# Filler matmuls on the tensor engine that keep its clock up during waits, from the end of attention to the expert phase

A Trainium2 kernel in raw Bass, reviewed for correctness before it was run.

## The reference

~~~python
import numpy as np
import jax
import jax.numpy as jnp
def _softmax(x, axis=-1):
    return jax.nn.softmax(x, axis=axis)
def _gelu(x):
    return jax.nn.gelu(x, approximate=True)
def _silu(x):
    return jax.nn.silu(x)
def _sigmoid(x):
    return jax.nn.sigmoid(x)
def _layernorm(x, axis=-1, eps=1e-05):
    m = jnp.mean(x, axis=axis, keepdims=True)
    v = jnp.var(x, axis=axis, keepdims=True)
    return (x - m) / jnp.sqrt(v + eps)
def _scatter_add(tgt, idx, src, axis=0):
    return tgt.at[idx].add(src)
def _segment_sum(src, seg, n):
    return jax.ops.segment_sum(src, seg, n)
kernel_name = 'mk_decoder_preln_d1_seqx_r8_1b7959'
def setup_inputs(seed: int=0):
    np.random.seed(seed)
    _w = jnp.asarray
    def _rec_inputs():
        import jax
        import jax.numpy as jnp
        _rk = jax.random.key(seed)
        x = -0.0003929 + 0.9999 * jax.random.normal(jax.random.fold_in(_rk, 1), (128, 64, 128), jnp.float32)
        _lenS = 64 - jax.random.randint(jax.random.fold_in(_rk, 7), (128,), 0, max(1, 64 // 4) + 1, jnp.int32)
        _lenS2 = 64 - jax.random.randint(jax.random.fold_in(_rk, 8), (128,), 0, max(1, 64 // 4) + 1, jnp.int32)
        _ctx_1024P = jax.random.normal(jax.random.fold_in(_rk, 11), (128, 16, 128), jnp.float32)
        _ctx_1024c = jax.random.dirichlet(jax.random.fold_in(_rk, 511), 0.3 * jnp.ones((16,), jnp.float32), (128, 64))
        _ctx_1024t = jnp.einsum('bsk,bkd->bsd', _ctx_1024c, _ctx_1024P)
        _ctx_1024t = _ctx_1024t * jax.lax.rsqrt(jnp.mean(jnp.square(_ctx_1024t)) + 1e-12) * 0.953939
        ctx_1024 = 2.81802e-05 + 1.00001 * (_ctx_1024t + 0.3 * jax.random.normal(jax.random.fold_in(_rk, 611), (128, 64, 128), jnp.float32))
        return (x, ctx_1024)
    x, ctx_1024 = _rec_inputs()
    def _L0_attn_setup():
        import jax, jax.numpy as jnp
        import numpy as np
        B, T, E, H = (2, 512, 128, 16)
        D = E // H
        EPS = 1e-06
        def _feature_map(x):
            return jnp.where(x > 0, x + 1.0, jnp.exp(x))
        key = jax.random.key(seed)
        ks = jax.random.split(key, 9)
        s = 1.0 / np.sqrt(E)
        return {'x': jax.random.normal(ks[0], (B, T, E), dtype=jnp.float32), 'wq': jax.random.uniform(ks[1], (E, E), jnp.float32, -s, s), 'bq': jax.random.uniform(ks[2], (E,), jnp.float32, -s, s), 'wk': jax.random.uniform(ks[3], (E, E), jnp.float32, -s, s), 'bk': jax.random.uniform(ks[4], (E,), jnp.float32, -s, s), 'wv': jax.random.uniform(ks[5], (E, E), jnp.float32, -s, s), 'bv': jax.random.uniform(ks[6], (E,), jnp.float32, -s, s), 'wo': jax.random.uniform(ks[7], (E, E), jnp.float32, -s, s), 'bo': jax.random.uniform(ks[8], (E,), jnp.float32, -s, s)}
    _L0_attn_all = _L0_attn_setup()
    _L0_attn_in = {k: v for k, v in _L0_attn_all.items() if k in ('wq', 'bq', 'wk', 'bk', 'wv', 'bv', 'wo', 'bo')}
    del _L0_attn_all
    def _L0_xattn_setup():
        import jax, jax.numpy as jnp
        import numpy as np
        import math
        B, L, D, H = (8, 256, 128, 16)
        E = D // H
        FACTOR = 1
        TOP_K = int(FACTOR * math.log(L))
        key = jax.random.key(seed)
        ks = jax.random.split(key, 11)
        s = 1.0 / math.sqrt(D)
        f32 = jnp.float32
        return {'queries': jax.random.normal(ks[0], (B, L, D), f32), 'keys': jax.random.normal(ks[1], (B, L, D), f32), 'values': jax.random.normal(ks[2], (B, L, D), f32), 'Wq': jax.random.normal(ks[3], (D, D), f32) * s, 'bq': jax.random.normal(ks[4], (D,), f32) * 0.01, 'Wk': jax.random.normal(ks[5], (D, D), f32) * s, 'bk': jax.random.normal(ks[6], (D,), f32) * 0.01, 'Wv': jax.random.normal(ks[7], (D, D), f32) * s, 'bv': jax.random.normal(ks[8], (D,), f32) * 0.01, 'Wo': jax.random.normal(ks[9], (D, D), f32) * s, 'bo': jax.random.normal(ks[10], (D,), f32) * 0.01}
    _L0_xattn_all = _L0_xattn_setup()
    _L0_xattn_in = {k: v for k, v in _L0_xattn_all.items() if k in ('Wq', 'bq', 'Wk', 'bk', 'Wv', 'bv', 'Wo', 'bo')}
    del _L0_xattn_all
    def _L0_ffn_setup():
        import jax, jax.numpy as jnp
        import numpy as np
        DIM = 128
        HIDDEN = 256
        N_EXPERTS = 8
        TOP_K = 2
        EPS = 1e-06
        def rms_norm(x, scale, eps=EPS):
            ms = jnp.mean(jnp.square(x.astype(jnp.float32)), axis=-1, keepdims=True)
            s = scale.astype(jnp.float32) * jax.lax.rsqrt(ms + eps)
            return x * s.astype(x.dtype)
        def moe_linear(xf, ids, W):
            E = W.shape[0]
            out = jnp.zeros((xf.shape[0], W.shape[1]), dtype=xf.dtype)
            for e in range(E):
                out = out + jnp.where((ids == e)[:, None], xf @ W[e].T, 0.0)
            return out
        key = jax.random.key(seed)
        k1, k2, k3, k4 = jax.random.split(key, 4)
        x = jax.random.normal(k1, (4, 512, DIM), dtype=jnp.float32)
        norm_scale = jnp.ones((DIM,), dtype=jnp.float32)
        w_router = jax.random.normal(k2, (N_EXPERTS, DIM), dtype=jnp.float32) / np.sqrt(DIM)
        lim_up = np.sqrt(6.0 / (DIM + 2 * HIDDEN))
        w_up = jax.random.uniform(k3, (N_EXPERTS, 2 * HIDDEN, DIM), dtype=jnp.float32, minval=-lim_up, maxval=lim_up)
        lim_dn = np.sqrt(6.0 / (HIDDEN + DIM))
        w_down = jax.random.uniform(k4, (N_EXPERTS, DIM, HIDDEN), dtype=jnp.float32, minval=-lim_dn, maxval=lim_dn)
        return {'x': x, 'norm_scale': norm_scale, 'w_router': w_router, 'w_up': w_up, 'w_down': w_down}
    _L0_ffn_all = _L0_ffn_setup()
    _L0_ffn_in = {k: v for k, v in _L0_ffn_all.items() if k in ('norm_scale', 'w_router', 'w_up', 'w_down')}
    del _L0_ffn_all
    return {'x': x, 'ctx_1024': ctx_1024, 'L0_attn_wq': _L0_attn_in['wq'], 'L0_attn_bq': _L0_attn_in['bq'], 'L0_attn_wk': _L0_attn_in['wk'], 'L0_attn_bk': _L0_attn_in['bk'], 'L0_attn_wv': _L0_attn_in['wv'], 'L0_attn_bv': _L0_attn_in['bv'], 'L0_attn_wo': _L0_attn_in['wo'], 'L0_attn_bo': _L0_attn_in['bo'], 'L0_xattn_Wq': _L0_xattn_in['Wq'], 'L0_xattn_bq': _L0_xattn_in['bq'], 'L0_xattn_Wk': _L0_xattn_in['Wk'], 'L0_xattn_bk': _L0_xattn_in['bk'], 'L0_xattn_Wv': _L0_xattn_in['Wv'], 'L0_xattn_bv': _L0_xattn_in['bv'], 'L0_xattn_Wo': _L0_xattn_in['Wo'], 'L0_xattn_bo': _L0_xattn_in['bo'], 'L0_ffn_norm_scale': _L0_ffn_in['norm_scale'], 'L0_ffn_w_router': _L0_ffn_in['w_router'], 'L0_ffn_w_up': _L0_ffn_in['w_up'], 'L0_ffn_w_down': _L0_ffn_in['w_down']}
def reference(x, ctx_1024, L0_attn_wq, L0_attn_bq, L0_attn_wk, L0_attn_bk, L0_attn_wv, L0_attn_bv, L0_attn_wo, L0_attn_bo, L0_xattn_Wq, L0_xattn_bq, L0_xattn_Wk, L0_xattn_bk, L0_xattn_Wv, L0_xattn_bv, L0_xattn_Wo, L0_xattn_bo, L0_ffn_norm_scale, L0_ffn_w_router, L0_ffn_w_up, L0_ffn_w_down):
    import jax
    import jax.numpy as jnp
    def _L0_attn_ref(x, wq, bq, wk, bk, wv, bv, wo, bo):
        import jax, jax.numpy as jnp
        import numpy as np
        B, T, E, H = (2, 512, 128, 16)
        D = E // H
        EPS = 1e-06
        def _feature_map(x):
            return jnp.where(x > 0, x + 1.0, jnp.exp(x))
        b, t, e = x.shape
        q = _feature_map(x @ wq + bq).reshape(b, t, H, D)
        k = _feature_map(x @ wk + bk).reshape(b, t, H, D)
        v = (x @ wv + bv).reshape(b, t, H, D)
        qT = jnp.moveaxis(q, 1, 0)
        kT = jnp.moveaxis(k, 1, 0)
        vT = jnp.moveaxis(v, 1, 0)
        S0 = jnp.zeros((b, H, D, D), dtype=x.dtype)
        z0 = jnp.zeros((b, H, D), dtype=x.dtype)
        def step(carry, qkv):
            S, z = carry
            qt, kt, vt = qkv
            S = S + jnp.einsum('bhd,bhe->bhde', kt, vt)
            z = z + kt
            num = jnp.einsum('bhd,bhde->bhe', qt, S)
            den = jnp.einsum('bhd,bhd->bh', qt, z)[..., None] + EPS
            return ((S, z), num / den)
        _, outT = jax.lax.scan(step, (S0, z0), (qT, kT, vT))
        out = jnp.moveaxis(outT, 0, 1).reshape(b, t, e)
        return out @ wo + bo
    def _L0_xattn_ref(queries, keys, values, Wq, bq, Wk, bk, Wv, bv, Wo, bo):
        import jax, jax.numpy as jnp
        import numpy as np
        import math
        B, L, D, H = (8, 256, 128, 16)
        E = D // H
        FACTOR = 1
        TOP_K = int(FACTOR * math.log(L))
        Bq, Lq, Dq = queries.shape
        q = (queries @ Wq + bq).reshape(Bq, Lq, H, E).transpose(0, 2, 3, 1)
        k = (keys @ Wk + bk).reshape(Bq, Lq, H, E).transpose(0, 2, 3, 1)
        v = (values @ Wv + bv).reshape(Bq, Lq, H, E).transpose(0, 2, 3, 1)
        q_fft = jnp.fft.rfft(q, axis=-1)
        k_fft = jnp.fft.rfft(k, axis=-1)
        corr = jnp.fft.irfft(q_fft * jnp.conj(k_fft), n=Lq, axis=-1)
        mean_value = corr.mean(axis=(1, 2))
        _, index = jax.lax.top_k(mean_value.mean(axis=0), TOP_K)
        weights = mean_value[:, index]
        tmp_corr = jax.nn.softmax(weights, axis=-1)
        idx = (jnp.arange(Lq)[None, :] + index[:, None]) % Lq
        gathered = v[..., idx]
        agg = jnp.einsum('bhekl,bk->bhel', gathered, tmp_corr)
        out = agg.transpose(0, 3, 1, 2).reshape(Bq, Lq, Dq)
        return out @ Wo + bo
    def _L0_ffn_ref(x, norm_scale, w_router, w_up, w_down):
        import jax, jax.numpy as jnp
        import numpy as np
        DIM = 128
        HIDDEN = 256
        N_EXPERTS = 8
        TOP_K = 2
        EPS = 1e-06
        def rms_norm(x, scale, eps=EPS):
            ms = jnp.mean(jnp.square(x.astype(jnp.float32)), axis=-1, keepdims=True)
            s = scale.astype(jnp.float32) * jax.lax.rsqrt(ms + eps)
            return x * s.astype(x.dtype)
        def moe_linear(xf, ids, W):
            E = W.shape[0]
            out = jnp.zeros((xf.shape[0], W.shape[1]), dtype=xf.dtype)
            for e in range(E):
                out = out + jnp.where((ids == e)[:, None], xf @ W[e].T, 0.0)
            return out
        B, S, D = x.shape
        skip = x
        xn = rms_norm(x, norm_scale)
        scores = (xn @ w_router.T).astype(jnp.float32)
        scores_topk, idx = jax.lax.top_k(scores, TOP_K)
        weights = jax.nn.softmax(scores_topk, axis=-1)
        xf = jnp.broadcast_to(xn[..., None, :], (B, S, TOP_K, D)).reshape(-1, D)
        ids = idx.reshape(-1)
        up = moe_linear(xf, ids, w_up)
        u, gate = jnp.split(up, 2, axis=-1)
        h = u * jax.nn.silu(gate)
        down = moe_linear(h, ids, w_down)
        down = down.reshape(B, S, TOP_K, D)
        out = jnp.sum(down * weights[..., None].astype(down.dtype), axis=-2)
        return out + skip
    x = x + _L0_attn_ref(_layernorm(x, axis=-1), L0_attn_wq, L0_attn_bq, L0_attn_wk, L0_attn_bk, L0_attn_wv, L0_attn_bv, L0_attn_wo, L0_attn_bo)
    x = x + _L0_xattn_ref(_layernorm(x, axis=-1), ctx_1024, ctx_1024, L0_xattn_Wq, L0_xattn_bq, L0_xattn_Wk, L0_xattn_bk, L0_xattn_Wv, L0_xattn_bv, L0_xattn_Wo, L0_xattn_bo)
    x = x + _L0_ffn_ref(_layernorm(x, axis=-1), L0_ffn_norm_scale, L0_ffn_w_router, L0_ffn_w_up, L0_ffn_w_down)
    return x
_drawn_inputs = setup_inputs
def setup_inputs(seed=0):
    import zlib
    import numpy as np
    out = dict(_drawn_inputs(seed))
    spreads = {'L0_ffn_norm_scale': (1.0, 0.2)}
    factors = {'L0_attn_wq': 8.0,
     'L0_attn_bq': 64.0,
     'L0_attn_wk': 4.26,
     'L0_attn_bk': 64.0,
     'L0_xattn_bq': 64.0,
     'L0_xattn_bk': 64.0,
     'L0_xattn_bv': 5.283,
     'L0_xattn_bo': 5.008}
    for name, (base, spread) in spreads.items():
        noise = np.random.default_rng([zlib.crc32(name.encode()), seed]).standard_normal(out[name].shape)
        drawn = base * np.exp(spread * noise) if base else spread * noise
        out[name] = jnp.asarray(drawn.astype(out[name].dtype))
    for name, factor in factors.items():
        out[name] = (out[name] * factor).astype(out[name].dtype)
    return out
~~~

## The kernel before

This version passed the check below.

Parts that the change does not touch are left out, as marked.

~~~python
from contextlib import ExitStack
import math
import concourse.bass as bass
from concourse import mybir
F32, BF16 = mybir.dt.float32, mybir.dt.bfloat16
I32, U32 = mybir.dt.int32, mybir.dt.uint32
ALU = mybir.AluOpType
ACT = mybir.ActivationFunctionType
AX = mybir.AxisListType
P = 128
B, L, E, H = 128, 64, 128, 16
D = E // H
D1 = D + 1
T = B * L
NT = T // P
GT = 4
NG = NT // GT
GW = GT * P
NE, HID, TOPK = 8, 256, 2
LAGS = 5
NPAIR = NE * (NE - 1) // 2
NPW = 32
NXI = NPAIR
XS = NXI // 2
UNROLL = 8
NX = 8
AHEAD = 5
PACK = 4
W_E = 2 * HID + 2 * E
ROW = E + 7
DEST, EXPERT, GATE, SLOPE, MEAN = E, E + 1, E + 3, E + 5, E + 6
NTAB = 4
BATCHES = [(0, 4), (4, 4), (8, 3), (11, 3), (14, 2)]
CHOICE = [7, 11, 14, 16, 18]
PAIRED = [8, 12, 15, 17, 18]
COUNTED = [9, 13, 16, 18, 18]
RANKED = [10, 14, 17, 19, 19]
STORED = [11, 12, 13]
LOADED = [4, 5, 6, 7, 8, 9, 10, 11]
NB = len(BATCHES)
MAXB = max(ng for _, ng in BATCHES) * GT
SEL_SCORED, SEL_GAP, SEL_PICKED = 6, 9, 15
NSORT = 16
PRE, EARLY_V = 5, 2
LN_EPS, ATT_EPS, RMS_EPS = 1e-5, 1e-6, 1e-6
DIAG_PARTS = [(0, 8), (8, 14)]
EARLY_B = 2 * GT * DIAG_PARTS[-1][1]
OCT = P // (B - EARLY_B)
PITCH = L * (2 * L + 1)
HEADS = [(0, 6), (6, 11), (11, 16)]
# ... lines 51 to 55 left out
def build(nc, x, ctx_t, ctx_r, wqkv_p, b_all, wo, wq2, wk2, wv2t, wo2, bq2, bk2, bv2, scale, w_router, w_experts,
          tri, stri, ident, iota, dest, walk, place, late_in, out):
    with ExitStack() as ctx:
        def sb(name, shape, dt=F32):
            return ctx.enter_context(nc.sbuf_tensor(name, shape, dt))
        def sem(name):
            return ctx.enter_context(nc.semaphore(name))
        def sems(name, n):
            return [sem(f"{name}{i}") for i in range(n)]
        gram_d = nc.dram_tensor("gram_d", (B * L * 2 * L,), F32).ap()
        gram_t = nc.dram_tensor("gram_t", ((B - EARLY_B) * PITCH,), F32).ap()
        prob_d = nc.dram_tensor("prob_d", (B * 2 * L,), F32).ap()
        xs_d = nc.dram_tensor("xs_d", (T, ROW), F32).ap()
# ... lines 69 to 93 left out
        NBIAS = 2 * E
# ... lines 95 to 100 left out
        X = sb("X", [P, NT, E])
# ... lines 102 to 114 left out
        R = sb("R", [P, H, D1, D])
# ... lines 116 to 179 left out
        PAIRS = NSORT // 2
# ... lines 181 to 184 left out
        SORT = 2 * PAIRS * P
# ... lines 186 to 191 left out
        LATE = NX * (ROW + E)
# ... lines 193 to 201 left out
        bank = [ctx.enter_context(nc.psum_tensor(f"bank{i}", [P, 512], F32)) for i in range(8)]
# ... lines 203 to 251 left out
        FIRST, LAST = -2, NG + 1
# ... lines 253 to 304 left out
        def _(sp):
# ... lines 306 to 353 left out
            for g in (NG - 2, NG - 1):
                if g == NG - 1:
                    sp.wait_ge(d_k, NG)
                    for early in range(2):
                        ctx_load(*grp(early))
# ... lines 359 to 403 left out
        def _(pool):
# ... lines 405 to 426 left out
            def features(g, p, r, k):
                t = GT * g + k
                pool.wait_ge(a_ex, t + 1)
                need(pool, b_mul, 3 * (t - 2 * GT) + 3)
                need(pool, a_outer, t - 2 * GT + 1)
                nc.gpsimd.tensor_tensor(qk[p][:, k, :], ex[k % 2][:], rl[k % 2][:], ALU.add).then_inc(a_f, 1)
            def outer_product(g, p, r, k):
# ... lines 434 to 438 left out
                nc.gpsimd.tensor_tensor(
                    outer[k], v9[k % 2][:].unsqueeze(3).broadcast_to([P, H, D1, D]),
                    kk.unsqueeze(2).broadcast_to([P, H, D1, D]), ALU.mult).then_inc(a_outer, 1)
            def slot(n, i):
                a0, a1, c = stage(n, i, 2), stage(n, i, 1), stage(n, i, -1)
# ... lines 444 to 490 left out
            def gather(m):
# ... lines 492 to 494 left out
                elif m >= NX:
                    pool.wait_ge(x_tr, (m - NX) // 2 + 1)
                    pool.wait_ge(x_eq, 2 * ((m - NX) // 2) + 2)
                rows = row_u[:, NT + m:NT + m + 1] if m < NXI else row_u[:, m - NXI:m - NXI + 1]
                nc.gpsimd.indirect_dma_start(xg[q], None, xs_d[:, :], bass.IndirectOffsetOnAxis(ap=rows, axis=0)
                                             ).then_inc(xg_in[q], 16)
            def write_rows(j):
# ... lines 502 to 504 left out
                nc.gpsimd.indirect_dma_start(
                    out[:, :], bass.IndirectOffsetOnAxis(ap=xg[(NXI + j) % NX][:, DEST:DEST + 1].bitcast(U32), axis=0),
                    yg[q], None).then_inc(yg_out[q], 16)
            pool.wait_ge(xs_out, 16 * NG)
            pool.wait_ge(r_idx, 1)
            settle(pool)
# ... lines 511 to 521 left out
        def _(act):
# ... lines 523 to 553 left out
            def slot(n, i):
                a0, a1, c, d = (stage(n, i, s) for s in (2, 1, -1, -2))
                if i is None and n == 1:
                    act.wait_ge(kk_mm, 1)
                    nc.scalar.activation(wkk[:], bank[7][:, 0:E + 1], ACT.Copy).then_inc(kk_w, 1)
                if i is None and n == NG:
                    act.wait_ge(fold_mm, 1)
                    nc.scalar.activation(wvo_s[:], bank[1][:, 0:E], ACT.Copy).then_inc(fold_w, 1)
# ... lines 562 to 575 left out
                if d:
                    g, p, r = d
                    need(act, d_tr, g)
                    norm(g, p, rs_c, c_rs, mr_c, c_mr, nb_c, c_nb, xh2, d_xh, GT // 2 if i is None and g == NG - 1 else GT)
                if d:
                    act.wait_ge(d_k, d[0] + 1)
# ... lines 582 to 594 left out
                if d:
# ... lines 596 to 598 left out
                    nc.scalar.activation(gd[p][:], bank[6][:, 0:GT * L].rearrange("p (t l) -> p t l", t=GT)
                                         .unsqueeze(2).broadcast_to([P, GT, 2, L]), ACT.Copy, scale=1.0 / E).then_inc(d_gd, 1)
            slots(act, slot)
            act.wait_ge(d_gd, NG)
            first_b = (NG - 1 - DIAG_PARTS[-1][1]) * 2 * GT + 1
            act.dma_start(bass.AP(gram_t.tensor, first_b * PITCH, [[2 * L, L], [2 * PITCH, GT], [1, 2 * L]]),
                          gd[(NG - 1) % 2][L:2 * L].rearrange("p t a b -> p t (a b)")).then_inc(gram_out[(NG - 1) % 2], 16)
            def copy_u(g):
                act.wait_ge(e_v, g + 1)
                if g >= PRE:
                    act.wait_ge(e_y, g - 1)
                nc.scalar.activation(u_of(g).rearrange("p t e -> p (t e)") if g < PRE - 2 else
                                     u[g % 2][:].rearrange("p t e -> p (t e)"), bank[g % 2][:], ACT.Copy).then_inc(e_u, 1)
            for g in range(EARLY_V):
                copy_u(g)
            act.wait_ge(mean_ch, MEAN_EXP)
            nc.scalar.activation(prob[:], scores[:], ACT.Exp, bias=neg_max[:, 0:1]).then_inc(prob_e, 1)
            for g in range(EARLY_V, PRE - 1):
                copy_u(g)
            act.wait_ge(prob_out, 16)
            act.wait_ge(circ_0, 2)
            for g in range(2):
                src = bass.AP(prob_d.tensor, g * (GT * 2 * 2 * L) + (2 * L + 1), [[1, L], [2 * 2 * L, GT], [1, L]])
                act.dma_start(circ[g][L:2 * L, :, L:2 * L], src).then_inc(circ_in[g], 16)
            copy_u(PRE - 1)
            def cross_slot(n):
                v, m, f = cross_stage(n, 1), cross_stage(n, -1), cross_stage(n, -2)
                if v and v[0] >= PRE:
                    copy_u(v[0])
                if m and m[0] >= NG - 2:
                    rows_of(m[0])
                if f:
# ... lines 631 to 633 left out
                    nc.scalar.activation(xrT[:], bank[3][:], ACT.Copy).then_inc(f_xT, 1)
                if m and m[0] < NG - 2:
                    rows_of(m[0])
                    clear(m[0])
                for b, t, w in batches_at(PAIRED, n):
                    act.wait_ge(f_sel[b % 2], SEL_PICKED * (b // 2) + SEL_GAP)
                    nc.scalar.activation(gap_e[:, t:t + w], gap[:, t:t + w], ACT.Exp).then_inc(s_exp, 1)
                if n == NG + 2:
                    for g in range(NG - 2, NG):
                        clear(g)
            def rows_of(g):
# ... lines 645 to 648 left out
            def clear(g):
# ... lines 650 to 652 left out
                nc.scalar.activation(X[:, GT * g:GT * g + GT, :].rearrange("p t e -> p (t e)"),
                                     zero[:, 0:1].broadcast_to([P, GW]), ACT.Copy).then_inc(cleared, 1)
            cross_slots(cross_slot)
            for b in range(NT // NSORT):
                act.wait_ge(o_tile, b + 1)
                need(act, o_mm, b - 1)
                nc.scalar.activation(is_row[b % 2][:, :, 0], is_tile[b % 2], ACT.Copy, scale=row_of).then_inc(o_part, 1)
            packs_act = [None, None]
            def expert_slot(n, i):
# ... lines 662 to 664 left out
                if xt:
# ... lines 666 to 668 left out
                    need(act, x_up, 2 * t - 2)
                    cols = slice(items_of(i, j)[0] * P if new else 0, (1 + new) * P)
                    nc.scalar.activation(xgT[p][:, cols], bank[0][:, cols], ACT.Copy, scale=scale_s[:, 0:1]).then_inc(x_xT, 1)
                if xt and (i is not None or xt[0] >= 0):
# ... lines 673 to 692 left out
        def _(dve):
# ... lines 694 to 742 left out
            def times_q(g, p, r, k, pieces):
# ... lines 744 to 746 left out
                for c in pieces:
# ... lines 748 to 751 left out
                    nc.vector.tensor_tensor(
                        R[:, lo:hi], bank[2 + c][:, 0:n_h * D1 * D].rearrange("p (h e d) -> p h e d", h=n_h, e=D1),
                        qq.unsqueeze(2).broadcast_to([P, n_h, D1, D]), ALU.mult).then_inc(b_mul, 1)
            def sum_heads(g, p, r, k):
                t = GT * g + k
                dve.wait_ge(b_mul, 3 * t + 3)
                if k == 0:
                    need(dve, c_on, g - 1)
# ... lines 760 to 781 left out
            def quotients(g, p, r):
                dve.wait_ge(c_rden, g + 1)
                need(dve, c_tr, g)
                nc.vector.tensor_tensor(
                    on[:].rearrange("p t (h d) -> p (t h) d", h=H), nd[p][:, :, :, 0:D].rearrange("p t h d -> p (t h) d"),
                    rden[:].unsqueeze(2).broadcast_to([P, GT * H, D]), ALU.mult).then_inc(c_on, 1)
            def add_attention(g, p, r):
                dve.wait_ge(c_y, g + 1)
# ... lines 790 to 793 left out
            def slot(n, i):
# ... lines 795 to 818 left out
                if i is None and n == -1:
                    dve.wait_ge(w_in, N_W)
                    nc.vector.tensor_copy(bv2_wide[:], bv2_s[:, 0:1].broadcast_to([P, P])).then_inc(fold_wide, 1)
                    fold_queries()
                if i is None and n == NG:
                    split_fold()
                if b:
# ... lines 826 to 841 left out
            dve.wait_ge(w_in, N_W)
            nc.vector.tensor_copy(xs[:, :, DEST:DEST + 1].bitcast(U32), dest_s[:].unsqueeze(2)).then_inc(s_gate, 1)
            nc.vector.tensor_scalar(wr_s[:], wr_s[:], scale_s[:, 0:1], None, ALU.mult).then_inc(setup, 1)
            nc.vector.tensor_copy(stri_b[:], stri_s[:]).then_inc(setup, 1)
            nc.vector.tensor_scalar(select[:, 0:NT], iota_s[:, 0:NT], tile_of_row, row_weight, ALU.is_equal, ALU.mult).then_inc(setup, 1)
            nc.vector.tensor_copy(iota2[:], iota_s[:, 0:P].unsqueeze(2).broadcast_to([P, P, 2])).then_inc(setup, 1)
            nc.vector.tensor_copy(tile2[:], iota_s[:, 0:NT]).then_inc(setup, 1)
            nc.vector.tensor_copy(ones_b[:], ones_f[:]).then_inc(setup, 1)
            nc.vector.tensor_scalar(rev[:], iota_s[:, 0:NE], -1.0, float(NE), ALU.mult, ALU.add).then_inc(setup, 1)
            dve.wait_ge(setup, 12)
            dve.wait_ge(s_used, 1)
            dve.wait_ge(made, 3)
            def last_rows(g, p):
# ... lines 855 to 862 left out
                for k in range(GT // 2, GT):
                    nc.vector.tensor_scalar(xh2[:, k, :], X[:, GT * g + k, :], rs_c[p][:, k:k + 1], nb_c[p][:, k:k + 1],
                                            ALU.mult, ALU.add).then_inc(d_xh, 1)
            last_rows(NG - 1, (NG - 1) % 2)
            n = 0
            def mean_step(ins, wait=True):
# ... lines 869 to 893 left out
            mean_step(nc.vector.tensor_scalar(prob2[:, :, 1:L], falling, prob_r[:, 0:1], None, ALU.mult), False)
            mean_step(nc.vector.tensor_scalar(prob2[:, :, 0:1], prob[:, 0:1].unsqueeze(1).broadcast_to([P, 2, 1]),
                                              prob_r[:, 0:1], None, ALU.mult), False)
            assert n == MEAN_STEPS
            def tiles(ap, m, w):
                return ap.unsqueeze(1).broadcast_to([P, m, w])
            def each(ap, m, w):
                return ap.unsqueeze(2).broadcast_to([P, m, w])
            def first_choice(b, t, m):
                at, chain, sel = SEL_PICKED * (b // 2), f_sel[b % 2], selection[b % 2]
# ... lines 904 to 934 left out
            def pairs_of_rows(b, t, m):
# ... lines 936 to 939 left out
                dve.wait_ge(chain, at + 12)
                nc.vector.tensor_tensor(sel.either[:, 0:m], sel.chosen[0][:, 0:m].unsqueeze(2).broadcast_to([P, m, 2, NE]),
                                        sel.chosen[1][:, 0:m].unsqueeze(2).broadcast_to([P, m, 2, NE]), ALU.add).then_inc(chain, 1)
                g, ng = t // GT, m // GT
                dve.wait_ge(e_rs, g + ng)
# ... lines 945 to 947 left out
                nc.vector.tensor_tensor(
                    picked[:, own, :].rearrange("p t (d e) -> p t d e", e=NE),
                    sel.either[:, 0:m, 0, :].unsqueeze(2).broadcast_to([P, m, NPW // NE, NE]), other, ALU.mult).then_inc(chain, 1)
                dve.wait_ge(e_vr, b + 1)
                nc.vector.scalar_tensor_tensor(xs[:, own, SLOPE], rs_e[:, 1, own], 1.0, vr_e[:, own], ALU.add, ALU.mult
# ... lines 953 to 1001 left out
            dve.wait_ge(s_used, NB + 1)
            r_step(nc.vector.tensor_tensor(cnt_m[:], sums_of, used[NB % 2][:].unsqueeze(1).broadcast_to([P, NTAB, NPAIR]), ALU.mult))
            r_step(nc.vector.tensor_reduce(sums[:], cnt_m[:], AX.X, ALU.add))
            start, end_a, end_b, end_x = (sums[:, j:j + 1] for j in range(NTAB))
# ... lines 1006 to 1015 left out
            r_step(nc.vector.tensor_tensor(
                pair_row, picked[:, :, 0:NPAIR], bank[0][:, 0:NPAIR].unsqueeze(1).broadcast_to([P, NT, NPAIR]), ALU.mult))
            r_step(nc.vector.tensor_reduce(base[:], pair_row, AX.X, ALU.add))
            r_step(nc.vector.tensor_tensor(place_i[:], rank[:], base[:], ALU.add))
            r_step(nc.vector.tensor_scalar(place_h[:], place_i[:], 7, None, ALU.arith_shift_right))
            r_step(nc.vector.tensor_copy(high[:], place_h[:]))
            r_step(nc.vector.scalar_tensor_tensor(low[:], high[:], -float(P), place_i[:], ALU.mult, ALU.add))
            for b in range(NT // NSORT):
                own = slice(b * NSORT, (b + 1) * NSORT)
                def pairs_by(ap, width):
                    return ap[:, own].rearrange("p (a k) -> p a k", k=2).unsqueeze(2).broadcast_to([P, PAIRS, width, 2])
                def column(width):
                    return iota2[:, 0:width, :].unsqueeze(1).broadcast_to([P, PAIRS, width, 2])
                need(dve, o_part, b - 1)
                nc.vector.tensor_tensor(is_tile[b % 2], column(NT), pairs_by(high, NT), ALU.is_equal).then_inc(o_tile, 1)
# ... lines 1031 to 1037 left out
            r_step(nc.vector.tensor_copy(tile_i[:], tiles), False)
            dve.wait_ge(o_mm, NT // NSORT)
            r_step(nc.vector.tensor_copy(row_t, bank[1][:, 0:P]))
            assert n == ROWS_READY
# ... lines 1042 to 1054 left out
            over = bank[4][:, 0:5 * NT].rearrange("p (m j) -> p m j", m=5)
            r_step(nc.vector.tensor_tensor(live[:], over[:, 3:5, :], row_pos.unsqueeze(1).broadcast_to([P, 2, NT]), ALU.is_gt), False)
            r_step(nc.vector.tensor_copy(e_pad[:, 1:NT + 1], over[:, 2, :]))
            r_step(nc.vector.scalar_tensor_tensor(live_e[:], over[:, 0:2, :], 1.0, live[:], ALU.add, ALU.mult), False)
# ... lines 1059 to 1068 left out
            r_step(nc.vector.tensor_scalar(item_x[:], live_x[:], 1.0, None, ALU.subtract))
            dve.wait_ge(cleared, NG)
            packs_dve = [None, None]
            def expert_slot(n, i):
# ... lines 1073 to 1077 left out
                if down:
                    j, t, q, r = down
                    p, gate = (n - 1) % 2, gt[(n - 1) % 4]
                    if i is None and j < 0:
                        for h in items_of(i, j):
# ... lines 1083 to 1085 left out
                            if h == items_of(i, j)[0]:
                                dve.wait_ge(x_dn, t + 1)
                                dve.wait_ge(x_gt, t + 1)
                                need(dve, x_acc, 2 * (j + XS))
                            else:
                                dve.wait_ge(x_acc, k)
                            nc.vector.scalar_tensor_tensor(acc, bank[6 + p][:, h * P:(h + 1) * P], gate[:, h:h + 1], acc,
                                                           ALU.mult, ALU.add).then_inc(x_acc, 2 // len(items_of(i, j)))
                        dve.wait_ge(x_acc, 2 * (j + XS) + 2)
                        nc.vector.engine_nop().then_inc(x_y, 1)
                    else:
                        dve.wait_ge(x_xl, j + 1)
                        if i is None and j == 0:
# ... lines 1099 to 1107 left out
                        if i is not None:
                            need(dve, yg_out[y], 16 * i + 16 * ((n - 1) // NX))
                        else:
                            need(dve, yg_out[y], 16 * (j // NX))
                        dve.wait_ge(x_y0, j + 1)
                        nc.vector.scalar_tensor_tensor(yg[y], bank[6 + p][:, P:2 * P], gate[:, 1:2], y0[:], ALU.mult, ALU.add
                                                       ).then_inc(x_y, 1)
                if up:
                    j, t, q, r = up
                    p, new = (n + 1) % 2, i is None and j < 0
                    dve.wait_ge(x_tr, t + 1)
                    for h in items_of(i, j):
                        if new:
                            row, item = xg[new_pair(j)[h][0]], item_x[:, 2 * (j + XS) + h:2 * (j + XS) + h + 1]
                        else:
                            row, item = xg[q], item_r[:, dyn(j, 1), h]
                        nc.vector.scalar_tensor_tensor(eq[p][:, h, :], row[:, EXPERT:EXPERT + TOPK], item,
                                                       row[:, GATE:GATE + TOPK], ALU.is_equal, ALU.mult
                                                       ).then_inc(x_eq, 2 // len(items_of(i, j)))
                    dve.wait_ge(x_eq, 2 * t + 2)
                    own = slice(items_of(i, j)[0], 2)
                    nc.vector.tensor_tensor(gt[(n + 1) % 4][:, own], eq[p][:, own, 0], eq[p][:, own, 1], ALU.add).then_inc(x_gt, 1)
                    need(dve, x_dn, t - 1)
                if up:
                    for h in items_of(i, j):
                        dve.wait_ge(x_silu, 2 * t + h + 1)
                        nc.vector.tensor_tensor(hid[p][h][:], bank[1 + 2 * p + h][:, 0:HID], silu[p][h], ALU.mult
                                                ).then_inc(x_h, 2 // len(items_of(i, j)))
            expert_slots(dve, expert_slot)
        @block.tensor
        def _(pe):
            def mm(o, l, r, start=True, stop=True):
                return nc.tensor.matmul(o, l, r, start=start, stop=stop, skip_group_check=True)
            def transposes(o, src):
                for k in range(GT):
                    last = nc.tensor.transpose(o[:, k * P:(k + 1) * P], src[:, k, :], id_s[:])
                return last
            def running_sums(g, p, r, k):
                t = GT * g + k
                pe.wait_ge(a_outer, t + 1)
                for c, (lo, hi) in enumerate(HEADS):
                    need(pe, b_mul, 3 * (t - 1) + c + 1)
                    mm(bank[2 + c][:, 0:(hi - lo) * D1 * D], tri_s[:], outer[k][:, lo:hi].rearrange("p h e d -> p (h e d)")
                       ).then_inc(b_run, 1)
            def project(g, p, r, k):
                t = GT * g + k
                if k == 0:
                    pe.wait_ge(a_xT, g + 1)
                need(pe, a_pev, 3 * t)
                mm(bank[1][:, 0:3 * E], xT[:, k * P:(k + 1) * P], wqkv[:]).then_inc(a_proj, 1)
            def slot(n, i):
                a1, b, c, d = (stage(n, i, s) for s in (1, 0, -1, -2))
                if i is None and n == 0:
                    pe.wait_ge(kk_ch, 4)
                    mm(bank[7][:, 0:E], wk2_s[:], wq2_s[:])
                    mm(bank[7][:, E:E + 1], wq2_s[:], bk2_s[:]).then_inc(kk_mm, 1)
                if i is None and n == NG:
                    pe.wait_ge(a_pev, 3 * NT)
                    pe.wait_ge(fold_wide, 1)
                    mm(bank[1][:, 0:E], wv2t_s[:], wo2_s[:])
                    mm(bank[0][:, 0:E], ones3[:], b_o2, True, False)
                    mm(bank[0][:, 0:E], bv2_wide[:], wo2_s[:], False, True).then_inc(fold_mm, 1)
                if a1:
                    pe.wait_ge(a_xh, GT * a1[0] + GT)
                    need(pe, a_xT, a1[0])
                    transposes(bank[0], xh).then_inc(a_tr, 1)
                if b:
                    running_sums(*b, 1)
                if a1:
                    if i is None and a1[0] == 0:
                        pe.wait_ge(w_ch, 2)
                    project(*a1, 0)
                if d:
                    g, p, r = d
                    pe.wait_ge(ct_in[p], 16 * r + 16)
                    need(pe, d_kT, g)
                    if i is None and g == 0:
                        pe.wait_ge(kk_w, 1)
                    mm(bank[7][:], wkk[:, 0:E], ct[p][:]).then_inc(d_k, 1)
                if a1:
                    project(*a1, 1)
                if c:
                    pe.wait_ge(c_on, c[0] + 1)
                    transposes(bank[5], on).then_inc(c_tr, 1)
                if b:
                    running_sums(*b, 2)
                if c:
                    g = c[0]
                    pe.wait_ge(c_oT, g + 1)
                    need(pe, d_gd, g - 1)
                    if i is None and g == 0:
                        pe.wait_ge(bias_ch, 8)
                    mm(bank[6][:], ones3[:], b_o, True, False)
                    for k in range(GT):
                        last = mm(bank[6][:, k * P:(k + 1) * P], oT[:, k * P:(k + 1) * P], wo_s[:], False, k == GT - 1)
                    last.then_inc(c_y, 1)
                if a1:
                    project(*a1, 2)
                if d:
                    g, p, r = d
                    pe.wait_ge(d_xh, GT * g + GT)
                    transposes(bank[5], xh2).then_inc(d_tr, 1)
                if b:
                    running_sums(*b, 3)
                if a1:
                    project(*a1, 3)
                if i is None and n == -1:
                    pe.wait_ge(w_in, N_W)
                if a1:
                    running_sums(*a1, 0)
                if d:
                    g = d[0]
                    pe.wait_ge(d_xT, g + 1)
                    pe.wait_ge(d_kT, g + 1)
                    if i is not None:
                        pe.wait_ge(c_x1, g + 2)
                    else:
                        pe.wait_ge(c_x1, min(g + 2, NG))
                    for k in range(GT):
                        for h in range(2):
                            cols = slice(k * P + h * L, k * P + h * L + L)
                            last = mm(bank[6][h * L:h * L + L, k * L:(k + 1) * L], k2T[:, cols], x2T[:, cols])
                    last.then_inc(d_gram, 1)
            pe.wait_ge(const_in, 64)
            pe.wait_ge(setup, 5)
            mm(bank[1][:, 0:3 * E], ones_f[:], wqkv[:]).then_inc(w_mean, 1)
            slots(pe, slot)
            def v_product(g, p, r):
                pe.wait_ge(ct_in[p], 16 * (NG // 2 + 1) + 16 * r)
                need(pe, e_u, g - 1)
                mm(bank[p][:], ones3[:], b_vo, True, False)
                for k in range(GT):
                    last = mm(bank[p][:, k * P:(k + 1) * P], ct[p][:, k * P:(k + 1) * P], wvo_s[:], False, k == GT - 1)
                last.then_inc(e_v, 1)
            pe.wait_ge(b_mul, 3 * NT)
            pe.wait_ge(fold_w, 1)
            pe.wait_ge(fold_ch, 9)
            for g in range(EARLY_V):
                v_product(*grp(g))
            pe.wait_ge(mean_ch, 1)
            mm(bank[4][:, 0:L], ones_f[:], mean_early[:], True, False)
            pe.wait_ge(mean_ch, MEAN_READY)
            mm(bank[4][:, 0:L], ones_f[:], mean_late[:], False, True).then_inc(mean_mm, 1)
            mm(bank[3][:, 0:L], late_of, mean_late[:]).then_inc(mean_mm, 1)
            for g in range(EARLY_V, PRE):
                v_product(*grp(g))
            def cross_slot(n):
                v, e, f, sc = (cross_stage(n, k) for k in (1, 0, -2, -3))
                if e:
                    g, p, r = e
                    pe.wait_ge(e_u, g + 1)
                    pe.wait_ge(circ_in[p], 32 * r + 32)
                    need(pe, e_x2, g)
                    for k in range(GT):
                        last = mm(bank[2][:, k * P:(k + 1) * P], circ[p][:, k, :], u_of(g)[:, k, :])
                    last.then_inc(e_y, 1)
                if v and v[0] >= PRE:
                    v_product(*v)
                if f:
                    g, p, r = f
                    pe.wait_ge(f_xr, GT * g + GT)
                    need(pe, f_xT, g)
                    for k in range(GT):
                        last = nc.tensor.transpose(bank[3][:, k * P:(k + 1) * P], xs[:, GT * g + k, 0:E], id_s[:])
                    last.then_inc(f_tr, 1)
                if sc:
                    g, p, r = sc
                    pe.wait_ge(f_xT, g + 1)
                    b, at = next((b, GT * (g - gb)) for b, (gb, ng) in enumerate(BATCHES) if gb <= g < gb + ng)
                    if at == 0:
                        need(pe, f_sel[b % 2], SEL_PICKED * (b // 2 - 1) + SEL_SCORED)
                    for k in range(GT):
                        last = mm(bank[4 + 2 * (b % 2)][:, (at + k) * NE:(at + k + 1) * NE], xrT[:, k * P:(k + 1) * P], wr_s[:])
                    last.then_inc(f_sc, 1)
                for b, t, m in batches_at(COUNTED, n):
                    counts = bank[5 + 2 * (b % 2)]
                    pe.wait_ge(f_sel[b % 2], SEL_PICKED * (b // 2) + SEL_PICKED)
                    need(pe, s_used, b)
                    mm(counts[:, 0:m * NPAIR], stri_b[:], picked[:, t:t + m, 0:NPAIR], True, False)
                    for k in range(m):
                        last = mm(counts[:, (k + 1) * NPAIR:(m + 1) * NPAIR], ones_b[:],
                                  picked[:, t + k:t + k + 1, 0:NPAIR].broadcast_to([P, m - k, NPAIR]), False, k == m - 1)
                    last.then_inc(s_cnt, 1)
            pe.wait_ge(setup, 11)
            cross_slots(cross_slot)
            pe.wait_ge(r_ch, START_READY)
            mm(bank[0][:, 0:NPAIR], ones_f[0:NPAIR, :], wide_f[0:NPAIR, 0:NPAIR]).then_inc(r_mm, 1)
            pe.wait_ge(r_ch, TILE_READY)
            mm(bank[2][:, 0:NXI], ones_f[0:NPAIR, :], wide_f[0:NPAIR, NPAIR:2 * NPAIR]).then_inc(r_mm, 1)
            for b in range(NT // NSORT):
                pe.wait_ge(o_low, b + 1)
                pe.wait_ge(o_part, b + 1)
                pe.wait_ge(o_whole, b + 1)
                for k in range(NSORT):
                    last = mm(bank[1][:, 0:P], is_row[b % 2][:, k // 2, :, :, k % 2], is_low[b % 2][:, k // 2, :, k % 2],
                              b + k == 0, b * NSORT + k == NT - 1)
                last.then_inc(o_mm, 1)
            pe.wait_ge(r_ch, ROWS_READY)
            mm(bank[3][:, 0:NT + NXI], row_t, select[:]).then_inc(r_mm, 1)
            pe.wait_ge(r_ch, BEGUN_READY)
            mm(bank[4][:, 0:5 * NT], ones_f[0:NPAIR, :], begun[0:NPAIR].rearrange("p m j -> p (m j)")).then_inc(r_mm, 1)
            pe.wait_ge(r_ch, MASK_READY)
            nc.tensor.transpose(bank[6][:, 0:P], new_mask[:], id_s[:]).then_inc(r_mm, 1)
            packs_pe = [None, None]
            def down_weights(n, i, h, k):
                if i is None and n < 0:
                    return w_s[:, NEW_EXPERT[2 * (n + XS) + h] * W_E + 2 * HID + k * E:][:, 0:E]
                if k == 0:
                    experts[h] = expert_of(nc.tensor.value_load, packs_pe, n, i, 0, h)
                return w_s[:, 2 * HID + k * E:][:, dyn(experts[h] * W_E, E)]
            experts = [None, None]
            def up_weights(n, i, h, c):
                if i is None and n + 1 < 0:
                    return w_s[:, NEW_EXPERT[2 * (n + 1 + XS) + h] * W_E + c * P:][:, 0:P]
                return w_tile[(n + 1) % 2][h][:, c * P:(c + 1) * P]
            def turn_rows(i, tr):
                j, t, q, r = tr
                new = i is None and j < 0
                need(pe, x_xT, t)
                for h, (qq, rr) in enumerate(new_pair(j) if new else [(q, r)]):
                    if not new or h in items_of(i, j):
                        pe.wait_ge(xg_in[qq], 16 * rr + (16 if qq > 0 else 0))
                        last = nc.tensor.transpose(bank[0][:, h * P:(h + 1) * P], xg[qq][:, 0:E], id_s[:])
                last.then_inc(x_tr, 1)
            def expert_slot(n, i):
                tr, up, down = (expert_stage(n, i, k) for k in (2, 1, 0))
                late_rows = i is None and n < 1 - XS
                if tr and not late_rows:
                    turn_rows(i, tr)
                if up:
                    j, t, q, r = up
                    p, new = (n + 1) % 2, i is None and j < 0
                    pe.wait_ge(x_xT, t + 1)
                    if not new:
                        pe.wait_ge(x_wa, 2 * j + 2)
                        pe.wait_ge(x_wv, j + 1)
                    for h in items_of(i, j):
                        need(pe, x_h, 2 * t - 3 + h)
                        for c in range(4):
                            last = mm(bank[1 + 2 * p + h][:, c * P:(c + 1) * P], up_weights(n, i, h, c),
                                      xgT[p][:, new * h * P:(new * h + 1) * P])
                        last.then_inc(x_up, 2 // len(items_of(i, j)))
                if tr and late_rows:
                    turn_rows(i, tr)
                if down:
                    j, t, q, r = down
                    p = n % 2
                    need(pe, x_y, t - 1)
                    for h in items_of(i, j):
                        pe.wait_ge(x_h, 2 * t + h + 1)
                        for k in range(2):
                            last = mm(bank[6 + p][:, h * P:(h + 1) * P], hid[p][h][:, k * P:(k + 1) * P],
                                      down_weights(n, i, h, k), k == 0, k == 1)
                    last.then_inc(x_dn, 1)
# ... lines 1362 to 1364 left out
def pair_walk():
    pairs = [(e, (e + d) % NE) for d in range(1, NE // 2 + 1) for e in range(NE if d < NE // 2 else NE // 2)]
    index = {frozenset(pair): c for c, pair in enumerate(pairs)}
    walk = []
    for e in range(NE - 1):
        rest = list(range(e + 1, NE))
        walk += [frozenset((e, f)) for f in (rest[::-1] if e % 2 else rest)]
    held = [[0, 1]]
    fresh = [0]
    for last, now in zip(walk, walk[1:]):
        gone, = last - now
        new, = now - last
        h = held[-1].index(gone)
        held.append([new if k == h else e for k, e in enumerate(held[-1])])
        fresh.append(h)
    return [index[pair] for pair in walk], held, fresh
PAIR_AT, HELD, FRESH = pair_walk()
NEW_EXPERT = [held[h] for held, h in zip(HELD, FRESH)]
START_READY = 4
TILE_READY = START_READY + 4
ROWS_READY = TILE_READY + 9
BEGUN_READY = ROWS_READY + 6
MASK_READY = BEGUN_READY + 5
PACK_READY = MASK_READY + 3 + PACK
N_W = 17 * 16
MEAN_READY = 2
MEAN_EXP = MEAN_READY + 7
MEAN_STEPS = MEAN_EXP + 4
_NAMES = ("x", "ctx_t", "ctx_r", "wqkv_p", "b_all", "wo", "wq2", "wk2", "wv2t", "wo2", "bq2", "bk2", "bv2", "scale",
          "w_router", "w_experts", "tri", "stri", "ident", "iota", "dest", "walk", "place", "late_in")
def _arrays(**v):
# ... lines 1396 to 1412 left out
    for k, pair in enumerate(PAIR_AT):
        last = [before[ends(k - 1, h)] if k else 0 for h in range(2)]
        walk[k] = [before[k], before[ends(k, 0)] - last[0], before[ends(k, 1)] - last[1],
                   before[ends(k, FRESH[k])] if k else before[0], np.arange(NPAIR) == pair]
        step = [a - b for a, b in zip(HELD[k], HELD[k - 1] if k else [0, 0])]
        steps[k] = [step[0], step[1], step[0] + NE * step[1]]
    place[:, 0:NT] = P * np.arange(NT)
# ... lines 1420 to 1444 left out
def kernel(**inputs):
# ... lines 1446 to 1451 left out
    args = [nc.dram_tensor(f"in_{n}", arrays[n].shape, _mybir.dt.from_np(arrays[n].dtype), kind="ExternalInput").ap()
            for n in _NAMES]
    out = nc.dram_tensor("out_x", (T, E), F32, kind="ExternalOutput").ap()
# ... lines 1455 to 1459 left out
~~~

## The change

The change fills the tensor engine's idle gaps with dummy matmuls so that its clock gate stays released through the tail of attention, the mean and correlation phase, routing and row placement. A helper `keep_warm(of, times)` multiplies the all-ones bf16 matrix `ones_b` by a broadcast of itself and writes a full 512-column result into a PSUM bank that is free at that point. The results are never read. One extra wait on `b_mul` makes bank 2 safe before the first burst.

~~~diff
--- before.py
+++ after.py
@@ -1154,8 +1154,11 @@
                 if k == 0:
                     pe.wait_ge(a_xT, g + 1)
                 need(pe, a_pev, 3 * t)
                 mm(bank[1][:, 0:3 * E], xT[:, k * P:(k + 1) * P], wqkv[:]).then_inc(a_proj, 1)
+            def keep_warm(of, times):
+                for _ in range(times):
+                    mm(bank[of][:], ones_b[:], ones_b[:].unsqueeze(1).broadcast_to([P, 512 // P, P]))
             def slot(n, i):
                 a1, b, c, d = (stage(n, i, s) for s in (1, 0, -1, -2))
                 if i is None and n == 0:
                     pe.wait_ge(kk_ch, 4)
@@ -1185,11 +1188,16 @@
                         pe.wait_ge(kk_w, 1)
                     mm(bank[7][:], wkk[:, 0:E], ct[p][:]).then_inc(d_k, 1)
                 if a1:
                     project(*a1, 1)
+                if i is None and n == NG:
+                    pe.wait_ge(b_mul, 3 * NT)
+                    keep_warm(2, 10)
                 if c:
                     pe.wait_ge(c_on, c[0] + 1)
                     transposes(bank[5], on).then_inc(c_tr, 1)
+                if i is None and n == NG:
+                    keep_warm(2, 2)
                 if b:
                     running_sums(*b, 2)
                 if c:
                     g = c[0]
@@ -1245,23 +1253,33 @@
             for g in range(EARLY_V):
                 v_product(*grp(g))
             pe.wait_ge(mean_ch, 1)
             mm(bank[4][:, 0:L], ones_f[:], mean_early[:], True, False)
+            keep_warm(7, 18)
             pe.wait_ge(mean_ch, MEAN_READY)
             mm(bank[4][:, 0:L], ones_f[:], mean_late[:], False, True).then_inc(mean_mm, 1)
             mm(bank[3][:, 0:L], late_of, mean_late[:]).then_inc(mean_mm, 1)
             for g in range(EARLY_V, PRE):
+                if g == PRE - 1:
+                    keep_warm(7, 6)
                 v_product(*grp(g))
+            keep_warm(7, 8)
             def cross_slot(n):
                 v, e, f, sc = (cross_stage(n, k) for k in (1, 0, -2, -3))
+                if n in (NG, NG + 1):
+                    keep_warm(0, 5)
                 if e:
                     g, p, r = e
                     pe.wait_ge(e_u, g + 1)
                     pe.wait_ge(circ_in[p], 32 * r + 32)
                     need(pe, e_x2, g)
                     for k in range(GT):
                         last = mm(bank[2][:, k * P:(k + 1) * P], circ[p][:, k, :], u_of(g)[:, k, :])
                     last.then_inc(e_y, 1)
+                    if g < PRE - 1:
+                        keep_warm(7, 3)
+                    if g == NG - 1:
+                        keep_warm(0, 4)
                 if v and v[0] >= PRE:
                     v_product(*v)
                 if f:
                     g, p, r = f
@@ -1287,28 +1305,36 @@
                     for k in range(m):
                         last = mm(counts[:, (k + 1) * NPAIR:(m + 1) * NPAIR], ones_b[:],
                                   picked[:, t + k:t + k + 1, 0:NPAIR].broadcast_to([P, m - k, NPAIR]), False, k == m - 1)
                     last.then_inc(s_cnt, 1)
+                    if t + m == NT:
+                        keep_warm(0, 4)
+                    elif n >= NG:
+                        keep_warm(0, 3)
             pe.wait_ge(setup, 11)
             cross_slots(cross_slot)
             pe.wait_ge(r_ch, START_READY)
             mm(bank[0][:, 0:NPAIR], ones_f[0:NPAIR, :], wide_f[0:NPAIR, 0:NPAIR]).then_inc(r_mm, 1)
             pe.wait_ge(r_ch, TILE_READY)
             mm(bank[2][:, 0:NXI], ones_f[0:NPAIR, :], wide_f[0:NPAIR, NPAIR:2 * NPAIR]).then_inc(r_mm, 1)
+            keep_warm(5, 16)
             for b in range(NT // NSORT):
                 pe.wait_ge(o_low, b + 1)
                 pe.wait_ge(o_part, b + 1)
                 pe.wait_ge(o_whole, b + 1)
                 for k in range(NSORT):
                     last = mm(bank[1][:, 0:P], is_row[b % 2][:, k // 2, :, :, k % 2], is_low[b % 2][:, k // 2, :, k % 2],
                               b + k == 0, b * NSORT + k == NT - 1)
                 last.then_inc(o_mm, 1)
+                keep_warm(5, 4 if b < NT // NSORT - 1 else 2)
             pe.wait_ge(r_ch, ROWS_READY)
             mm(bank[3][:, 0:NT + NXI], row_t, select[:]).then_inc(r_mm, 1)
             pe.wait_ge(r_ch, BEGUN_READY)
             mm(bank[4][:, 0:5 * NT], ones_f[0:NPAIR, :], begun[0:NPAIR].rearrange("p m j -> p (m j)")).then_inc(r_mm, 1)
+            keep_warm(5, 4)
             pe.wait_ge(r_ch, MASK_READY)
             nc.tensor.transpose(bank[6][:, 0:P], new_mask[:], id_s[:]).then_inc(r_mm, 1)
+            keep_warm(5, 6)
             packs_pe = [None, None]
             def down_weights(n, i, h, k):
                 if i is None and n < 0:
                     return w_s[:, NEW_EXPERT[2 * (n + XS) + h] * W_E + 2 * HID + k * E:][:, 0:E]
~~~

## The check

The check is the build for the chip, then a run in the instruction-level simulator with its race detector on. The run must end, and the outputs must be finite and agree with the reference within bounds. The ways it can end:

A. it passes
B. a data race: two accesses to the same memory (SBUF, PSUM or DRAM) that nothing orders, a PSUM bank conflict among them
C. a semaphore race: a wait that different increments can meet, or an increment or clear that is not ordered with a wait and can change what the wait sees
D. deadlock or hang: instructions wait on each other for ever, whether the build finds the cycle, the simulator stops, or the run times out
E. NaN or inf turns up in an output or on the way
F. wrong values: finite, but they differ from the reference by more than the check allows
G. a read of memory that was never written or still holds another tile's data, or an access out of bounds
H. the build refuses the kernel: no space, an operand or instruction that the hardware rules do not allow, or a check of the builder such as low-precision accumulation
I. the chip stops the program with an error

## The review, before the run

Each `keep_warm` call reads `ones_b` and overwrites all of one bank, with `start` and `stop` set. It increments no semaphore. Two questions remain at each site: is the bank free, and is `ones_b` already written?

**Operand `ones_b` (least trust).** The only visible writer is on the vector engine: `nc.vector.tensor_copy(ones_b[:], ones_f[:]).then_inc(setup, 1)`.
- This block follows the vector engine's attention slots. It holds seven increments of `setup`, and `dve.wait_ge(setup, 12)` closes it, so five came earlier and `ones_b` is number 11.
- The old code respected this with `pe.wait_ge(setup, 11)` just before `cross_slots`.
- The mean-phase fillers are safe. They follow `pe.wait_ge(mean_ch, 1)`, and mean steps start only after the vector engine has passed `setup` 12. All later fillers inherit this.
- `keep_warm(2, 10)` and `keep_warm(2, 2)` run inside attention slot `n == NG`. So far the tensor engine has waited only for `setup` 5, and the new `pe.wait_ge(b_mul, 3 * NT)` says nothing about `ones_b`.
- Program order makes the write come later. In slot NG stage c is group NG-1, and the vector engine's `add_attention` waits `c_y` ≥ NG. The tensor engine issues that `c_y` after both fillers. Only after its slots does the vector engine reach the setup block.
- These twelve matmuls therefore read `ones_b` before its copy. This is a fixed order, not a race: fillers, then `c_y`, then `add_attention`, then the copy.
- If `ones_b` has its own storage, the bytes were never written and the simulator holds NaN there. The products would be harmless on chip, because stage e later overwrites bank 2, but the read itself is invalid.
- Two things could rescue it: an earlier write in lines left out, or storage shared with a buffer already filled. The `setup` count of 5 + 7 = 12 argues against an earlier counted write.

**Bank 2 in slot NG.** Its readers are `times_q`, counted by `b_mul`. At 3·NT all reads are done, and the next writer is the tensor engine's own stage e. Safe.

**Deadlock from the new `b_mul` wait.** `c_on` = NG, the next wait on that path, already depends on `sum_heads`, which waits for `b_mul` 3·NT. No new cycle.

**Bank 7.** The last `d_k` product is consumed before `d_kT` = NG, which the tensor engine awaits in its final stage d. Odd count batches use bank 7 from `COUNTED[1]` = 13. The fillers stop at g = 3, so there is no overlap.

**Bank 0.** Stage e of group 15 waits `e_u` ≥ 16, so `copy_u(14)` has read bank 0. The fillers at the end of n = 15 and at n = 16 to 18 come after it. The `bank[0][:, 0:NPAIR]` product follows them all, and later fillers use bank 5.

**Bank 5.** The last even count batch is b = 4. Its visible schedule puts ranking at slot 19, before the `r_ch` steps. `TILE_READY` is awaited before `keep_warm(5, 16)`. No later visible product uses bank 5. Safe as far as shown.

**Shapes and rules.** The output is [128, 512] and the moving operand [128, 4, 128], both operands bf16 into fp32. The count products already mix a 2-D output with a broadcast 3-D operand. 512 fp32 columns fill exactly one bank, as the Trainium skill's PSUM page allows.

**Accumulation groups.** No filler falls inside an open group in its own bank. `keep_warm(7, 18)` sits between the two halves of the bank 4 group, but clears only bank 7. The fillers between batches of the bank 1 group write bank 5.

**Values.** No dummy result reaches a consumer.

The main doubt is how the early read is reported: as a read of unwritten memory, or as NaN appearing in a matmul.

A 17%, B 7%, C 1%, D 2%, E 27%, F 2%, G 41%, H 2%, I 1%

Forecast: G

## The result

The version read memory that it had not written, or went out of bounds.

~~~text
RuntimeError: Attempt to read data for sbuf tensor ones_b (id: 33) accessed memory that's uninitialized
~~~

## The repair

A later version passed the same check. Against the failing version:

~~~diff
--- before.py
+++ after.py
@@ -1151,19 +1151,19 @@
                        ).then_inc(b_run, 1)
             def project(g, p, r, k):
                 t = GT * g + k
                 if k == 0:
                     pe.wait_ge(a_xT, g + 1)
                 need(pe, a_pev, 3 * t)
                 mm(bank[1][:, 0:3 * E], xT[:, k * P:(k + 1) * P], wqkv[:]).then_inc(a_proj, 1)
             def keep_warm(of, times):
                 for _ in range(times):
-                    mm(bank[of][:], ones_b[:], ones_b[:].unsqueeze(1).broadcast_to([P, 512 // P, P]))
+                    mm(bank[of][:], ones3[:], ones3[:].unsqueeze(1).broadcast_to([P, 512 // P, P]))
             def slot(n, i):
                 a1, b, c, d = (stage(n, i, s) for s in (1, 0, -1, -2))
                 if i is None and n == 0:
                     pe.wait_ge(kk_ch, 4)
                     mm(bank[7][:, 0:E], wk2_s[:], wq2_s[:])
                     mm(bank[7][:, E:E + 1], wq2_s[:], bk2_s[:]).then_inc(kk_mm, 1)
                 if i is None and n == NG:
                     pe.wait_ge(a_pev, 3 * NT)
                     pe.wait_ge(fold_wide, 1)
@@ -1207,20 +1207,24 @@
                         pe.wait_ge(bias_ch, 8)
                     mm(bank[6][:], ones3[:], b_o, True, False)
                     for k in range(GT):
                         last = mm(bank[6][:, k * P:(k + 1) * P], oT[:, k * P:(k + 1) * P], wo_s[:], False, k == GT - 1)
                     last.then_inc(c_y, 1)
                 if a1:
                     project(*a1, 2)
                 if d:
                     g, p, r = d
+                    if i is None and g == NG - 1:
+                        keep_warm(2, 6)
                     pe.wait_ge(d_xh, GT * g + GT)
                     transposes(bank[5], xh2).then_inc(d_tr, 1)
+                    if i is None and g == NG - 1:
+                        keep_warm(2, 2)
                 if b:
                     running_sums(*b, 3)
                 if a1:
                     project(*a1, 3)
                 if i is None and n == -1:
                     pe.wait_ge(w_in, N_W)
                 if a1:
                     running_sums(*a1, 0)
                 if d:
~~~

## Which parts matter

Each of these was run through the same check:

- only the part of the repair at lines 1160 to 1160 (from `mm(bank[of][:], ones_b[:], ones_b[:].unsqueeze(1).broadcast_to([P, 512`) of the failing version: passed the check
- only the part of the repair at lines 1216 to 1218 (from `pe.wait_ge(d_xh, GT * g + GT)`) of the failing version: read memory that it had not written, or went out of bounds, as before

## Why

**The fault.** The new helper is `mm(bank[of][:], ones_b[:], ones_b[:].unsqueeze(1).broadcast_to([P, 512 // P, P]))`. Its only input is `ones_b`. Two calls, `keep_warm(2, 10)` and `keep_warm(2, 2)`, stand in the attention slot under `if i is None and n == NG:`. They issue twelve matmuls before `ones_b` has been written.

**Where `ones_b` is written.** The only writer shown is on the vector engine: `nc.vector.tensor_copy(ones_b[:], ones_f[:]).then_inc(setup, 1)`. It belongs to the setup block placed after the vector engine's attention slots. That block has seven `setup` increments and ends in `dve.wait_ge(setup, 12)`, so five came earlier. The copy is sixth of the seven, which makes it number 11. In the code shown, the version before the change read `ones_b` only in `cross_slot`, after `pe.wait_ge(setup, 11)`.

**The order of events.**
1. By slot NG the tensor engine has waited on `setup` only for 5. The added `pe.wait_ge(b_mul, 3 * NT)` protects bank 2, not the operand.
2. In slot NG, stage c handles group NG-1. The tensor engine issues both fillers, then the projection that ends in `last.then_inc(c_y, 1)`.
3. `add_attention` waits with `dve.wait_ge(c_y, g + 1)`, which is NG for that group. The vector engine can leave its slots only after this.
4. Only then does it reach the setup block and copy into `ones_b`.

By this order the read precedes the write on every run, so it is a fixed order and not a race. The vector engine's calls of `slots` and `add_attention` are in lines left out, so their places are inferred. The first filler in slot NG reads bytes nobody has written, and the simulator stops with "accessed memory that's uninitialized" for `ones_b`. The message names the tensor and not the instruction. The instruction follows from program order, because these are the first `ones_b` reads the tensor engine issues in the code shown.

The fillers from the mean phase onward do not have this fault. They follow `pe.wait_ge(mean_ch, 1)`, and the mean steps come after the vector engine's `setup` 12.

**The repair.** The line that removes the fault replaces `ones_b` with `ones3` in both operands of the helper. That line alone passed the check. `ones3` is already a stationary operand in stage c, whose first use, at `g == 0`, comes after the tensor engine's `pe.wait_ge(setup, 5)` ahead of its slots. It is also read by one of the fold products in slot NG, ahead of the fillers in code order. It is therefore written long before slot NG. This cures the early read rather than hiding it, since every filler now reads defined data.

The other part adds `keep_warm(2, 6)` and `keep_warm(2, 2)` around the last `transposes(bank[5], xh2)`. Alone it fails as before, so it is not what removes the fault. It is more filler in another gap.

Two other cures fit the evidence: copy `ones_b` before the vector engine's slots, with a matching wait on the tensor engine, or drop the two slot-NG calls. Both are not run.

**Not settled.** The lines that allocate and write `ones3` are left out, so its shape and the exact wait that covers its write are inferred from its uses and from the passing run. No timing is shown, so whether the fillers keep the clock up is unknown.

## On a chip

Probably no wrong output on a chip. The twelve products would be formed from whatever bytes `ones_b` held, and they land in bank 2, whose next use in the code shown is stage e, which overwrites all 512 columns with `start` set; by the Trainium skill's PSUM page such a matmul overwrites rather than adds. This rests on the code and that page; no chip run is shown.

## The review in hindsight

The review forecast G and named the mechanism the tool reported. The deciding step was to question the fillers' operand as well as their destination banks: "They follow `pe.wait_ge(mean_ch, 1)`" cleared the later calls, and "So far the tensor engine has waited only for `setup` 5" condemned the two in slot NG. Numbering the copy as increment 11 and chaining filler, `c_y`, `add_attention`, copy indicated that the read comes first. That spoke against a data race, though the vector engine's call sites are in lines left out.

One argument was weaker than it looked. The review wrote that "The `setup` count of 5 + 7 = 12 argues against an earlier counted write". The writers behind the first five increments are not shown, so the count cannot exclude one of them being an earlier write of `ones_b`. The old `pe.wait_ge(setup, 11)` ahead of the first use was the better evidence, because it marks the point where the operand was taken to be ready.

## What to carry to other kernels

A dummy instruction whose result is discarded still reads its operands, so check when each operand is first written, not only whether the destination is free. When an existing tensor is used earlier than before, find the wait that guarded its old first use, and see whether the new place lies behind an equal wait on the same engine. If one helper is called from many phases, test the earliest call first: here, by the order of the code, the later calls come after the copy into `ones_b` and the first two do not.
